# A change to a kernel

A Trainium2 kernel in raw Bass. Each change is traced through the code before it is run; then its result is given, and at the end why.

## The inputs

From the reference program:

~~~python
kernel_name = 'mk_recurrent_d2_jaxref_r8_bc4d9f'
~~~

The reference program's inputs, by name, type and shape:

~~~text
L0_attn_x: float32 [16, 256, 128]
L0_attn_gamma: float32 [128]
L0_attn_w_q: float32 [128, 1024]
L0_attn_w_kv: float32 [128, 2048]
L0_attn_null_kv: float32 [16, 4, 64]
L0_attn_q_scale: float32 [64]
L0_attn_k_scale: float32 [64]
L0_attn_w_out: float32 [1024, 128]
L0_ffn_gate_W: float32 [128, 8]
L0_ffn_gate_b: float32 [8]
L0_ffn_W1: float32 [8, 128, 512]
L0_ffn_b1: float32 [8, 512]
L0_ffn_W2: float32 [8, 512, 128]
L0_ffn_b2: float32 [8, 128]
L1_attn_Wq: float32 [128, 128]
L1_attn_Wk: float32 [128, 128]
L1_attn_Wv: float32 [128, 128]
L1_attn_Wfc: float32 [128, 128]
L1_attn_bfc: float32 [128]
L1_attn_gamma: float32 [128]
L1_attn_beta: float32 [128]
L1_ffn_Wg: float32 [128, 8]
L1_ffn_W1: float32 [8, 128, 512]
L1_ffn_b1: float32 [8, 512]
L1_ffn_W2: float32 [8, 512, 128]
L1_ffn_b2: float32 [8, 128]
~~~

## The kernel

This version passes the check below. Parts that the changes do not touch are left out, as marked.

~~~python
import concourse.bass as bass
from concourse import mybir
from contextlib import ExitStack
F32, I32 = mybir.dt.float32, mybir.dt.int32
ACT, ALU, AX = mybir.ActivationFunctionType, mybir.AluOpType, mybir.AxisListType
NB, N, D = 16, 256, 128
P = 128
T = NB * N
NT = T // P
H, DH = 16, 64
HC = H // 2
# ... lines 12 to 22 stand in the diff
EPS = 1e-5
NEG = -1e30
BIG = float(1 << 20)
RSQRT_MAGIC = float(0x5F3759DF)
NTHR = T // BLK
ROW = D + 1
FB = 5
NFILL = 12
FILL = 2 * ROW
YROWS = 64 * ROW
C_ID, C_TRI, C_NB, C_M1, C_W8, C_RS, C_THR, C_JJ = 0, 128, 256, 320, 576, 584, 840, 856
C_END = C_JJ + (NBLK1 + 1)
NPAIR = H // 2
NU, NQ = 12, 8
RING_USES = {
    0: ([("unit", 8, 1)], [("unit", 10, 1)]),
# ... lines 39 to 47 left out
def step_uses(b, g, part):
    more = min(2, NB - 1 - b) if isinstance(b, int) else 2
# ... lines 50 to 61 left out
    for _u in step_order(_b):
        RING_AT[_b, _u] = RING_START + len(RING_AT)
# ... lines 64 to 70 stand in the diff
    out_v = a["out"].rearrange("b (t p) d -> p (b t) d", p=P)
    ctx = ExitStack()
    with ctx:
        def sb(name, shape, dt=F32):
            return ctx.enter_context(nc.sbuf_tensor(name, shape, dt))
        def sem(name):
            return ctx.enter_context(nc.semaphore(name))
        bank = [ctx.enter_context(nc.psum_tensor(f"bank{i}", [P, 512], F32)) for i in range(8)]
        RING, SBANK, TBANK, MISC, OB = bank[0:2], bank[2:4], bank[4:6], bank[6], bank[7]
        const = sb("const", [P, C_END])
# ... lines 81 to 83 left out
        ones = sb("ones", [P, P])
        fill = sb("fill", [P, FILL])
# ... lines 86 to 96 left out
        VE, RSTD, T1, T2 = (small[:, 240 + 32 * i:272 + 32 * i] for i in range(4))
        G1W, G2W = small[:, 368:400], small[:, 400:432]
# ... lines 99 to 105 stand in the diff
        def take(n, rows=P):
            at[0] += n
            assert at[0] <= ARENA, at[0]
            return arena[0:rows, at[0] - n:at[0]]
        raw = take(2 * 4 * 512).rearrange("p (t n) -> p t n", t=2)
        sq = take(2 * 512).rearrange("p (i n) -> p i n", i=2)
        spare = take(1600)
# ... lines 113 to 159 left out
        LG = take(NT * E)
# ... lines 161 to 166 left out
        nm1, den1, rd1 = take(4), take(8), take(8)
        EQ, R1, R2 = (take(256) for _ in range(3))
# ... lines 169 to 178 stand in the diff
        OF = arena[:, O1:2 * FC1 - O1].rearrange("p (k n) -> p k n", k=2)[:, :, 0:NT * D].rearrange("p k (t d) -> p k t d", d=D)
        GA = arena[:, 0:2 * NT * D].rearrange("p (k t n) -> p k t n", k=2, t=NT)
        def ffn_buffers(wb, b2b, xb, hT, xbT, yb, idx):
            return (wb.rearrange("p (i n) -> p i n", i=NBUF), b2b.rearrange("p (i n) -> p i n", i=NBUF),
# ... lines 183 to 189 stand in the diff
                           RSf[:, 1536:1536 + SIZES[3]], RSf[:, 1536 + SIZES[3]:1536 + SIZES[3] + SIZES[4]],
                           RA[:, 0:SIZES[5]], RA[:, SIZES[5]:SIZES[5] + SIZES[6]])
        at[0] = FFN1_AT
# ... lines 193 to 198 stand in the diff
            "const_in", "x_in0", "x_in1", "x_in2", "gate_in", "gate1_in", "gamma_in", "wq_in", "wkv_in", "wq_scaled", "wkv_scaled", "nkp_in", "alibi_in", "lg_read", "nv_full", "nv_evac", "scales_in", "w_in", "zero_done", "xe_zero", "ones_ready", "c15_ready", "dve_step",
            "stats_ready", "xn_ready", "xn2_ready", "tok_T", "tok_evac", "tok2_T", "tok2_evac", "logits_full", "lg_evac", "mask_ready",
            "rank_full", "rank_evac", "scale_ready", "nk_ready", "nk_full", "nk_evac", "wqT_full", "wqT_evac", "wn_full", "wn_evac", "owner_ready", "slots_ready", "scattered",
# ... lines 202 to 209 left out
        class Chain:
            def __init__(self, eng, s):
                self.eng, self.s, self.n = eng, s, 0
            def __call__(self, ins):
                ins.then_inc(self.s, 1)
                self.n += 1
                self.eng.wait_ge(self.s, self.n)
# ... lines 217 to 230 left out
        def rsqrt(eng, link, out, x, t1, t2, seed=True, rounds=3):
# ... lines 232 to 256 left out
        def norm_twice(v, link, src, i0, n, stats=True):
# ... lines 258 to 280 left out
        def normalise_tiles(act, src, dst, i0, n, stats, done):
            act.wait_ge(S["stats_ready"], stats)
            for i in range(i0, i0 + n):
                act.activation(dst[:, i], src[:, i], ACT.Identity, bias=NMR[:, i:i + 1], scale=RSTD[:, i:i + 1])\
                   .then_inc(done, 1)
        te = lambda x: x.rearrange("p (t e) -> p t e", e=E)
        et = lambda x: x.rearrange("p (e t) -> p e t", e=E)
        cc = lambda lo, n: const[:, lo:lo + n]
        def masks(v, link, mem, M1):
            LG, EQ, TOT, INC, MX, KM, PZ, CNT, CMP = mem
# ... lines 291 to 297 left out
        def totals(v, mem, keep, before, total):
            TOT = mem[2]
# ... lines 300 to 303 left out
        def counts(v, link, mem):
            LG, EQ, TOT, INC, MX, KM, PZ, CNT, CMP = mem
# ... lines 306 to 331 stand in the diff
            link(v.tensor_tensor(te(EQ), te(M1), CNT[:, 24:32].unsqueeze(1).to_broadcast([P, NT, E]), ALU.mult))
            link(v.tensor_reduce(KM, te(EQ), AX.X, ALU.add))
# ... lines 334 to 337 left out
        def mask_part(v, link, g, k):
            t0, n = group_tiles(g)
# ... lines 340 to 355 left out
            if k == 4:
                link(v.tensor_tensor(eq, eq, w8, ALU.mult))
                link(v.tensor_reduce(km, eq, AX.X, ALU.max))
                v.tensor_tensor(M12[:, t0:t0 + n, 1], eq, up(km), ALU.is_equal).then_inc(S["mask_ready"], 1)
        def positions(v, link, g, ranked):
            t0, n = group_tiles(g)
# ... lines 362 to 366 left out
            v.tensor_scalar(slots[:, 1, t0:t0 + n], VAL[:, t0:t0 + n, 1], -1.0, None, ALU.mult).then_inc(S["slots_ready"], 1)
        def held(v, link):
            v.wait_ge(S["rank_evac"], 1 + len(GROUPS))
            v.tensor_copy(padtab, RUN[0:1, 0:E]).then_inc(S["pads_ready"], 1)
            link(v.tensor_scalar(CEN, cc(C_JJ, E), float(SPAN), float(CENTRE), ALU.mult, ALU.add))
            link(v.tensor_tensor(OFF, RUN[:, 0:E], CEN, ALU.subtract))
            link(v.scalar_tensor_tensor(out=SECOND, in0=RUN[:, E:2 * E], scalar=-1.0, in1=CEN, op0=ALU.add, op1=ALU.add))
# ... lines 374 to 395 stand in the diff
            up = lambda x: x.unsqueeze(2).to_broadcast([P, NT, E])
            if part == 0:
# ... lines 398 to 418 left out
        def scatter_rows(pool, layer, k, tiles, done):
# ... lines 420 to 426 stand in the diff
                with eng.Fori(0, n) as i:
                    for q in range(NBUF):
# ... lines 429 to 460 stand in the diff
                sp.wait_ge(S["filled"], 16 * (1 + NFILL + E))
            else:
# ... lines 463 to 511 stand in the diff
                if more >= 2:
                    turn(j + 2, (q + 2) % NBUF, i + (q + 2) // NBUF)
                if more >= 1:
                    up(j + 1, (q + 1) % NBUF, i + (q + 1) // NBUF)
                down(j, q)
            turn(0, 0, 0)
            turn(1, 1, 0)
# ... lines 519 to 525 stand in the diff
        def ffn_scalar(act, layer, nblk, base, counts):
            HB = bank[2:6]
            wb, hT, yb = FFNB[layer][0], FFNB[layer][3], FFNB[layer][5]
            def gelu(j, q, i):
# ... lines 530 to 574 stand in the diff
                    silu2(j - 1, (q + NBUF - 1) % NBUF)
                if more:
                    evac_x(j + 2, (q + 2) % NBUF, i + (q + 2) // NBUF)
                add_b2(j, q, i)
            evac_x(0, 0, 0)
            evac_x(1, 1, 0)
            for j in range(flat):
# ... lines 582 to 588 stand in the diff
            if not layer:
                silu2(nblk - 1, (nblk - 1) % NBUF)
        loads0 = (0,) * NBUF
        loads1 = tuple((NBLK0 + NBUF - 1 - q) // NBUF for q in range(NBUF))
# ... lines 593 to 599 stand in the diff
        SETS = [(0, 1), (2, 3), (4, 5), (6, 7)] + [(b,) for b in range(8, NB - 2)] + [(NB - 2, NB - 1)]
# ... lines 601 to 607 left out
        def _(sp):
# ... lines 609 to 612 left out
            sp.dma_start(gamma0, a["L0_attn_gamma"].unsqueeze(1)).then_inc(S["gamma_in"], 16)
            sp.dma_start(const[:, :], a["const"]).then_inc(S["const_in"], 16)
# ... lines 615 to 618 left out
            for h in range(2):
                sp.dma_start(qscale[64 * h:64 * h + 64], a["L0_attn_q_scale"].unsqueeze(1)).then_inc(S["scales_in"], 16)
                sp.dma_start(kscale[64 * h:64 * h + 64], a["L0_attn_k_scale"].unsqueeze(1)).then_inc(S["scales_in"], 16)
            load_x(2)
            sp.dma_start(gateb, a["L0_ffn_gate_b"].unsqueeze(0).to_broadcast([P, E])).then_inc(S["gate_in"], 16)
            sp.dma_start(gw0, a["L0_ffn_gate_W"]).then_inc(S["gate_in"], 16)
            sp.dma_start(nvT, a["nvT"]).then_inc(S["w_in"], 16)
            sp.dma_start(wo0, a["L0_attn_w_out"].rearrange("(c p) n -> p c n", p=P)).then_inc(S["w_in"], 16)
# ... lines 627 to 634 stand in the diff
                k = (last - i * n) // 16
                sp.dma_start(flat[i * n:i * n + 16 * k].rearrange("(p r) d -> p r d", p=16),
                             fill[0:16, :].unsqueeze(1).to_broadcast([16, k, FILL])).then_inc(S["filled"], 16)
# ... lines 638 to 676 left out
            sp.dma_start(gamma1, a["L1_attn_gamma"].unsqueeze(1)).then_inc(S["l1w_in"], 16)
            sp.dma_start(beta1, a["L1_attn_beta"].unsqueeze(1)).then_inc(S["l1w_in"], 16)
            sp.dma_start(bfc, a["L1_attn_bfc"].unsqueeze(0).to_broadcast([P, D])).then_inc(S["l1w_in"], 16)
# ... lines 680 to 695 left out
            for i in range(2):
                half = slice(i * NPAIR // 2, (i + 1) * NPAIR // 2)
# ... lines 698 to 715 left out
        def _(pool):
            pool.memset(fill[:, :], 0.0).then_inc(S["zero_done"], 1)
            pool.wait_ge(S["zero_done"], 1)
            pool.memset(fill[:, :].rearrange("p (r d) -> p r d", d=ROW)[:, :, D].bitcast(I32), 1 << 20).then_inc(S["zero_done"], 1)
            pool.memset(ones[:, :], 1.0).then_inc(S["ones_ready"], 1)
# ... lines 721 to 749 left out
            for k in range(2, 6):
                w = wqkv[:, 512 * k:512 * k + 512]
                pool.tensor_tensor(w, w, gamma0.to_broadcast([P, 512]), ALU.mult).then_inc(S["wkv_scaled"], 1)
# ... lines 753 to 755 left out
            def scale_out(b, p):
                last = isinstance(b, int) and b == NB - 1
# ... lines 758 to 784 left out
            def second_ids(g):
                t0, n = group_tiles(g)
# ... lines 787 to 793 left out
            def send_rows(g, k, lo=0, hi=None):
                t0, n = group_tiles(g)
# ... lines 796 to 800 left out
            def step(b, tiles=(), normalised=False, group=None, choice=0):
                p = b % 2
                tiles = list(tiles)
                if b + 1 < NB and not normalised:
                    normalise(b + 1)
                if b + 2 < NB:
                    squares(b + 2, lambda i: ring_use(b, ("unit", i, 2)), range(2))
                if b > FB + 1:
                    norm_root(b - FB - 2)
                if b:
                    scale_out(b - 1, 1 - p)
                for i in range(2, NQ):
                    if b + 2 < NB:
                        squares(b + 2, lambda i: ring_use(b, ("unit", i, 2)), (i,))
                    if group is not None:
                        send_rows(group, choice, *((i - 2, i - 1) if i < 6 else (2 * i - 8, 2 * i - 6)))
                    n = 1 + (i > 5)
                    scatter_rows(pool, 0, 0, tiles[:n], "scattered")
                    tiles = tiles[n:]
                    if b > FB and i >= 6:
                        residual0(b - FB - 1, i - 6)
# ... lines 822 to 834 left out
            def last_ids():
                t0, n = group_tiles(5)
# ... lines 837 to 839 left out
            def last_rows():
                t0, n = group_tiles(5)
                pool.wait_ge(S["copy_ids"], 1)
                pool.wait_ge(S["copied"], n)
                for i in range(n):
                    pool.indirect_dma_start(
                        xe[1][:, :], bass.IndirectOffsetOnAxis(ap=slots[:, 1, t0 + i:t0 + i + 1], axis=0), XNC[:, i, :], None,
                        bounds_check=NOROWS - 1, oob_is_err=False).then_inc(S["scattered"], 16)
# ... lines 848 to 870 left out
        def _(pe):
# ... lines 872 to 889 left out
            def ranks1(g, out):
                t0, n = group_tiles(g)
# ... lines 892 to 901 left out
            def turn1(m, out):
                t0, n = first_tile(m), 2 * len(SETS[m])
# ... lines 904 to 907 left out
            def logits1(m, out):
                t0, n = first_tile(m), 2 * len(SETS[m])
# ... lines 910 to 996 left out
            def step(b, p, i, more=2, before=True, flushed=False):
                g = RANK_STEP.get(b) if isinstance(b, int) else None
                def ring(c, part):
                    for use in step_uses(b, c, part):
                        if use == ("unit", 0, 2):
                            pe.wait_ge(S[f"xa_in{p}"], (i + 1) * 16)
                        ring_in(use, ring_bank(b, use), b, (p + use[2]) % 2)
                for c in range(NPAIR):
                    if c + 1 < NPAIR:
                        pe.wait_ge(S["ttr_done"], b * 16 + (2 * c + 2))
                        scores(p, c + 1)
                    elif more:
                        pe.wait_ge(S["ttr_done"], b * 16 + 16)
                        pe.wait_ge(S["ring_evac"], ring_use(b, ("qk", NQ - 1, 1)) + 1)
                        scores(1 - p, 0)
                    if c:
                        if isinstance(b, int) and b == 0 and c == 1:
                            pe.wait_ge(S["lg_read"], 1)
                        weigh(b, p, c - 1)
                    elif before and not flushed:
                        weigh(b - 1, 1 - p, NPAIR - 1)
                    ring(c, 0)
                    turn_p(b, c)
                    if c == 0 and before and not flushed:
                        turn_comb(b - 1)
                    if c == 3 and more:
                        if before:
                            pe.wait_ge(S["comb_evac"], b)
                        if g is not None:
                            pe.wait_ge(S["rank_evac"], 2 + g)
                        if isinstance(b, int) and b == 0:
                            pe.wait_ge(S["rank_evac"], 1)
                        null_scores(1 - p)
                    if c >= 4 and before:
                        if c == 4 and more:
                            pe.wait_ge(S["sn_step"], b * 3 + 4)
                        project(b - 1, 1 - p, (c - 4) // 2, c % 2)
                    ring(c, 1)
                    if isinstance(b, int) and b == 0 and c == 1:
                        ranks(M1_0, MISC[:, 0:256], MISC[:, 256:512])
                    if g is not None and c == 2:
                        pe.wait_ge(S["comb_evac"], b)
                        ranks1(g, MISC)
# ... lines 1040 to 1193 left out
        def _(act):
# ... lines 1195 to 1204 left out
            def tokens1(m, src):
                t0, n = first_tile(m), 2 * len(SETS[m])
                return act.activation(RSf[:, P * t0:P * (t0 + n)], src[:, 0:P * n], ACT.Copy)
            def logits1(m, src):
                t0, n = first_tile(m), 2 * len(SETS[m])
                return act.activation(LG[:, E * t0:E * (t0 + n)], src[:, 0:E * n], ACT.Copy)
            def ring_out(use, n_use, bnk, p):
                act.wait_ge(S["ring_full"], n_use + 1)
                src = RING[bnk]
# ... lines 1214 to 1251 left out
            def step(b, p, more=2, before=True, x1=None, first=False):
                def ring(c, part):
                    for use in step_uses(b, c, part):
                        ring_out(use, ring_use(b, use), ring_bank(b, use), (p + use[2]) % 2)
                for c in range(NPAIR):
                    if c == 0 and before:
                        out_evac(b - 1, 1 - p, 3)
                    elif c and c % 2 == 0:
                        out_evac(b, p, c // 2 - 1)
                    if c + 1 < NPAIR:
                        probs(b, p, c + 1, 0)
                    elif more:
                        probs(b + 1, 1 - p, 0, 0)
                    ring(c, 0)
                    if c + 1 < NPAIR:
                        probs(b, p, c + 1, 1)
                    elif more:
                        probs(b + 1, 1 - p, 0, 1)
                    if c == NPAIR - 1:
                        null_probs(b)
                    ring(c, 1)
                    if c == 4 and x1:
                        second_layer_norm(x1 - 1)
                    if first and c < 7:
                        first_norm(act, 4 + 4 * c, 4, 2)
# ... lines 1277 to 1338 left out
            def last_copy():
                t0, n = group_tiles(5)
                for i in range(n):
                    act.activation(XNC[:, i, 0:D], xr[:, t0 + i], ACT.Identity, bias=NMR[:, t0 + i:t0 + i + 1],
                                   scale=RSTD[:, t0 + i:t0 + i + 1]).then_inc(S["copied"], 1)
# ... lines 1344 to 1384 left out
        def _(v):
# ... lines 1386 to 1391 left out
            def seeds(a_):
                x, y, half = (m[:, :, :].rearrange("p t n -> p (t n)") for m in (ss, rn, xh))
# ... lines 1394 to 1451 left out
            def null_scores(b, p):
# ... lines 1453 to 1460 left out
                v.scalar_tensor_tensor(out=nsn[:, p], in0=snr, scalar=-1.0, in1=nbias, op0=ALU.mult,
                                       op1=ALU.subtract).then_inc(S["sn_step"], 1)
                v.wait_ge(S["sn_step"], b * 3 + 2)
                v.tensor_reduce(nmn[:, p], nsn[:, p].rearrange("p (h n) -> p h n", n=2), AX.X, ALU.min).then_inc(S["sn_step"], 1)
# ... lines 1465 to 1481 left out
            def null_sub(b, p):
                v.wait_ge(S["ttr_done"], b * 16 + 16)
                v.tensor_tensor(ntmp.rearrange("p (h n) -> p h n", n=2), nm[:, p].unsqueeze(2).to_broadcast([P, 2 * H, 2]),
                                nsn[:, p].rearrange("p (h n) -> p h n", n=2), ALU.subtract).then_inc(S["nsub_done"], 1)
            def denominators(b, p):
                v.wait_ge(S["pn_done"], b + 1)
                v.tensor_reduce(dsum, pn.rearrange("p (h n) -> p h n", n=2), AX.X, ALU.add).then_inc(S["den_step"], 1)
# ... lines 1489 to 1502 left out
            def fold_weights():
# ... lines 1504 to 1507 left out
                v.tensor_scalar(wturn[:, 3], wv1, T2[:, 0:1], None, ALU.subtract).then_inc(S["l1w_ready"], 1)
# ... lines 1509 to 1512 left out
            def norm_rows(m):
# ... lines 1514 to 1517 left out
                link(ins)
# ... lines 1519 to 1525 stand in the diff
                    if routing and c == 2:
                        totals(v, mem0, RANK0, MISC[:, 0:256], MISC[:, 256:512])
# ... lines 1528 to 1536 stand in the diff
                        rows_max(b, p, c + 1)
                    elif more:
# ... lines 1539 to 1588 left out
            first_logits()
# ... lines 1590 to 1596 stand in the diff
            token_ids().then_inc(S["ids_ready"], 1)
            v.tensor_scalar(RUN[:, 0:E], cc(C_JJ, E), float(SPAN), float(CENTRE), ALU.mult, ALU.add)
# ... lines 1599 to 1630 left out
            def behind(j):
# ... lines 1632 to 1688 left out
            positions(v, link, 5, MISC)
# ... lines 1690 to 1698 stand in the diff
            gate_powers(v, link)
# ... lines 1700 to 1747 left out
def kernel(**inputs):
# ... lines 1749 to 1756 left out
    for h in range(H):
        half = slice(DH * (h % 2), DH * (h % 2) + DH)
# ... lines 1759 to 1776 left out
~~~

## The check

Each version is built for the chip and then run in the instruction-level simulator with its race detector on. The run must end, and the outputs must be finite and agree with the reference within bounds. A version can fail by a data race, a semaphore race, a deadlock, NaN or inf, wrong values, a read of memory that it has not written, or a refusal by the build. The simulator fills memory that was never written with NaN and refuses most reads of bytes that still belong to an earlier tile.

## Change 1, to the kernel above

~~~diff
--- before.py
+++ after.py
@@ -12,11 +12,19 @@
 NNULL = 2
 E, DFF = 8, 512
 FC = DFF // P
-BLK = 256
+BLK = 128
+DBL = 2 * BLK
 CAP = 2 * 2 * T // E
-NBLK0 = (T + E * (BLK - 1)) // BLK
-NBLK1 = (2 * T + E * (BLK - 1)) // BLK
-SPAN, CENTRE = 2 * T + BLK, T
+UNITS_OF = ((T + E * (BLK - 1)) // BLK, (2 * T + E * (BLK - 1)) // BLK)
+NSMALL = E + 1
+NBIG = tuple((u - NSMALL) // 2 for u in UNITS_OF)
+NBLK0, NBLK1 = (n + NSMALL for n in NBIG)
+SMALL = ((5, 7, 9, 11, 13, 15, 17, 19, 23), tuple(range(7, 40, 4)))
+SMALL_OF_FOUR = ((1, 3), (3,))
+PERIOD = ((4, 19), (4, 39))
+assert all((u - NSMALL) % 2 == 0 for u in UNITS_OF) and (NBLK0, NBLK1) == (24, 40)
+NOROWS0 = UNITS_OF[0] * BLK
+SPAN, CENTRE = 2 * T + DBL, T
 NOROWS = E * SPAN
 NBUF = 4
 WCOLS = 2 * DFF + FC
@@ -64,7 +72,7 @@
 RING_ALL = RING_START + len(RING_AT)
 UNITS = [(0, 0), (0, 1), (0, 2), (0, 3), (1, 0), (1, 1), (1, 2), (1, 3), (0, 4), (0, 5), (1, 4), (1, 5)]
 def block_kernel(nc, a):
-    xe = (nc.dram_tensor("expert_rows0", (NBLK0 * BLK, ROW), F32).ap(), nc.dram_tensor("expert_rows1", (NOROWS + BLK, ROW), F32).ap())
+    xe = (nc.dram_tensor("expert_rows0", (NOROWS0 + DBL, ROW), F32).ap(), nc.dram_tensor("expert_rows1", (NOROWS + DBL, ROW), F32).ap())
     yt = (nc.dram_tensor("expert_out0", (T, D), F32).ap(), nc.dram_tensor("expert_out1", (YROWS, D), F32).ap())
     rdd = nc.dram_tensor("recip_rows", (H, N), F32).ap()
     x_v = a["L0_attn_x"].rearrange("b (t p) d -> p (b t) d", p=P)
@@ -99,7 +107,7 @@
         ST6 = small[:, 432:624].rearrange("p (n s) -> p n s", s=6)
         gw1, gw0 = small[:, 624:632], small[:, 632:640]
         slots = sb("slots", [P, 2, NT], I32)
-        owner = sb("owner", [1, NBLK1 + 1], I32)
+        owner = sb("owner", [1, NBLK1], I32)
         ARENA = 38840
         arena = sb("arena", [P, ARENA])
         at = [0]
@@ -169,10 +177,12 @@
         LIMS = take(512)
         KM, PZ = take(32), take(32)
         LIM, KEPT = take(2 * NT), take(2 * NT).rearrange("p (t k) -> p t k", k=2)
-        CEN, OFF, SECOND, N1, LIM2, N2, HELD, NBLK, BEND, BST, BASE, STEPS = (take(E) for _ in range(12))
+        CEN, OFF, SECOND, N1, LIM2, N2, HELD, BASE, UNI = (take(E) for _ in range(9))
         LIM16 = take(2 * E)
-        CMP, RSJ = take(320), take(NBLK1 + 1)
-        rowtab, padtab = take(NBLK1 + 1).bitcast(I32)[0:1, :], take(E).bitcast(I32)[0:1, :]
+        FX, UX, CGX, HALF = take(E + 1), take(E + 1), take(E + 1), take(2 * E)
+        FIRST, STEPS = take(2 * (E + 1)), take(2 * (E + 1))
+        CMP, RSJ = take(NBLK1 * (E + 1)), take(NBLK1)
+        rowtab1, padtab = take(NBLK1).bitcast(I32)[0:1, :], take(E).bitcast(I32)[0:1, :]
         XNC = take(4 * ROW).rearrange("p (t d) -> p t d", d=ROW)
         O1, FC1, FFN1_AT = 10784, 24128, 14880
         assert at[0] <= O1 and O1 + NT * D <= FFN1_AT and 2 * FC1 - O1 <= ARENA
@@ -183,7 +193,7 @@
                     xb.rearrange("p (i t n) -> p i t n", i=NBUF, t=2), hT.rearrange("p (i n) -> p i n", i=2),
                     xbT.rearrange("p (i n) -> p i n", i=2), yb.rearrange("p (i n) -> p i n", i=NBUF),
                     idx.bitcast(I32).rearrange("p (i n) -> p i n", i=NBUF))
-        SIZES = (NBUF * WCOLS, NBUF * D, NBUF * 2 * ROW, 2 * FC * BLK, 2 * BLK, NBUF * 2 * D, NBUF * 2)
+        SIZES = (NBUF * WCOLS, NBUF * D, NBUF * 2 * ROW, 2 * FC * DBL, 2 * DBL, NBUF * 2 * D, NBUF * 2)
         XNf = XN[:, :, :].rearrange("p t d -> p (t d)")
         RSf = RS_[:, :, :].rearrange("p t d -> p (t d)")
         FFN0 = ffn_buffers(XNf[:, 0:SIZES[0]], spare[:, 0:SIZES[1]], spare[:, SIZES[1]:SIZES[1] + SIZES[2]],
@@ -193,6 +203,15 @@
         FFN1 = ffn_buffers(*[take(n) for n in SIZES])
         assert at[0] <= FC1
         FFNB = (FFN0, FFN1)
+        t0 = [0]
+        def part(n):
+            t0[0] += n
+            assert t0[0] <= SIZES[1] + SIZES[2]
+            return spare[:, t0[0] - n:t0[0]]
+        TAB0 = [part(n) for n in (E + 1, E + 1, E + 1, 2 * E, E, 2 * (E + 1), 2 * (E + 1), max(E * NTHR, NBLK0 * (E + 1)), NBLK0)]
+        rowtab0 = spare[0:1, SIZES[1] + SIZES[2]:SIZES[1] + SIZES[2] + NBLK0].bitcast(I32)
+        rowtab = (rowtab0, rowtab1)
+        TAB = (TAB0, [FX, UX, CGX, HALF, UNI, FIRST, STEPS, CMP, RSJ])
         th = RA[:, SIZES[5] + SIZES[6]:SIZES[5] + SIZES[6] + 4 * D].rearrange("p (i n) -> p i n", i=2)
         LG0 = OT1[:, :, :].rearrange("p c n -> p (c n)")
         S = {n: sem(n) for n in (
@@ -306,26 +325,62 @@
             link(v.tensor_tensor_scan(INC, cc(C_RS, 256), TOT, 0.0, ALU.mult, ALU.add))
             link(v.tensor_copy(CNT[:, 0:8], et(INC)[:, :, NT - 1]))
             link(v.tensor_tensor(INC, INC, TOT, ALU.subtract))
-        def blocks(v, link, cnt, nblk, bend, bst, cmp):
-            cm = cmp[:, 0:E * NTHR].rearrange("p (e k) -> p e k", e=E)
-            link(v.tensor_tensor(cm, cnt.unsqueeze(2).to_broadcast([P, E, NTHR]),
-                                 cc(C_THR, NTHR).unsqueeze(1).to_broadcast([P, E, NTHR]), ALU.is_gt))
-            link(v.tensor_reduce(nblk, cm, AX.X, ALU.add))
-            link(v.tensor_tensor_scan(bend, ones[:, 0:E], nblk, 0.0, ALU.mult, ALU.add))
-            link(v.tensor_tensor(bst, bend, nblk, ALU.subtract))
-        NJ = NBLK1 + 1
-        def owners(v, link, layer, bend, cmp, tmp):
-            cj = cmp[0:1, 0:NJ * E].rearrange("p (j e) -> p j e", e=E)
-            link(v.tensor_tensor(cj, const[0:1, C_JJ:C_JJ + NJ].unsqueeze(2).to_broadcast([1, NJ, E]),
-                                 bend[0:1].unsqueeze(1).to_broadcast([1, NJ, E]), ALU.is_ge))
-            link(v.tensor_reduce(tmp, cj, AX.X, ALU.add))
-            link(v.tensor_scalar(tmp, tmp, float(E - 1), None, ALU.min))
-            v.tensor_copy(owner[:, :], tmp).then_inc(S["owner_ready"], 1)
+        def blocks(v, link, layer, held, nthr):
+            FX, UX, CGX, HALF, UNI, _, _, CMP, _ = TAB[layer]
+            cm = CMP[:, 0:E * nthr].rearrange("p (e k) -> p e k", e=E)
+            half = HALF.rearrange("p (e k) -> p e k", k=2)
+            v.memset(FX[:, 0:1], 0.0)
+            v.memset(UX[:, 0:1], 0.0)
+            link(v.tensor_tensor(cm, held.unsqueeze(2).to_broadcast([P, E, nthr]),
+                                 cc(C_THR, nthr).unsqueeze(1).to_broadcast([P, E, nthr]), ALU.is_gt))
+            link(v.tensor_reduce(half, cm.rearrange("p e (k two) -> p e two k", two=2), AX.X, ALU.add))
+            v.tensor_tensor_scan(FX[:, 1:E + 1], ones[:, 0:E], half[:, :, 1], 0.0, ALU.mult, ALU.add)
+            link(v.tensor_tensor(UNI, half[:, :, 0], half[:, :, 1], ALU.add))
+            v.tensor_scalar(FX[:, 1:E + 1], FX[:, 1:E + 1], float(NBIG[layer]), None, ALU.min)
+            link(v.tensor_tensor_scan(UX[:, 1:E + 1], ones[:, 0:E], UNI, 0.0, ALU.mult, ALU.add))
+            link(v.scalar_tensor_tensor(out=CGX, in0=FX, scalar=-2.0, in1=UX, op0=ALU.mult, op1=ALU.add))
+        def of_blocks(layer):
+            n, nb = NBLK0 if layer == 0 else NBLK1, NBIG[layer]
+            cj = TAB[layer][7][0:1, 0:n * (E + 1)].rearrange("p (j e) -> p j e", e=E + 1)
+            return nb, n, cj
+        def owners(v, link, layer):
+            FX, _, CGX, _, _, _, _, _, RSJ = TAB[layer]
+            nb, n, cj = of_blocks(layer)
+            v.memset(cj[:, :, 0:1], 1.0)
+            for lo, hi, ends in ((0, nb, FX), (nb, n, CGX)):
+                ins = v.tensor_tensor(cj[:, lo:hi, 1:E + 1], const[0:1, C_JJ:C_JJ + hi - lo].unsqueeze(2).to_broadcast([1, hi - lo, E]),
+                                      ends[0:1, 1:E + 1].unsqueeze(1).to_broadcast([1, hi - lo, E]), ALU.is_ge)
+            link(ins)
+            link(v.tensor_reduce(RSJ[0:1, 0:n], cj, AX.X, ALU.add))
+            v.tensor_scalar(owner[:, 0:n], RSJ[0:1, 0:n], -1.0, float(E - 1), ALU.add, ALU.min).then_inc(S["owner_ready"], 1)
             v.wait_ge(S["owner_ready"], layer + 1)
-            return cj
+        def tables(v, link, layer):
+            FX, UX, CGX, _, _, FIRST, STEPS, _, RSJ = TAB[layer]
+            nb, n, cj = of_blocks(layer)
+            first, steps = (x.rearrange("p (k e) -> p k e", k=2) for x in (FIRST, STEPS))
+            v.memset(first[:, :, 0:1], 0.0)
+            v.memset(steps[:, :, E:E + 1], BIG)
+            if layer:
+                v.scalar_tensor_tensor(out=first[:, 0, 1:E + 1], in0=FX[:, 0:E], scalar=-float(DBL), in1=BASE, op0=ALU.mult, op1=ALU.add)
+                link(v.scalar_tensor_tensor(out=first[:, 1, 1:E + 1], in0=FX[:, 1:E + 1], scalar=float(DBL), in1=BASE, op0=ALU.mult, op1=ALU.add))
+                link(v.scalar_tensor_tensor(out=first[:, 1, 1:E + 1], in0=UX[:, 0:E], scalar=-float(BLK), in1=first[:, 1, 1:E + 1], op0=ALU.mult, op1=ALU.add))
+            else:
+                v.tensor_scalar(first[:, 0, 1:E + 1], CGX[:, 0:E], float(BLK), None, ALU.mult)
+                link(v.tensor_scalar(first[:, 1, 1:E + 1], FX[:, 1:E + 1], float(DBL), None, ALU.mult))
+            link(v.tensor_tensor(steps[:, :, 0:E], first[:, :, 1:E + 1], first[:, :, 0:E], ALU.subtract))
+            for k, (lo, hi) in enumerate(((0, nb), (nb, n))):
+                ins = v.tensor_tensor(cj[:, lo:hi], cj[:, lo:hi], steps[0:1, k].unsqueeze(1).to_broadcast([1, hi - lo, E + 1]), ALU.mult)
+            link(ins)
+            link(v.tensor_reduce(RSJ[0:1, 0:n], cj, AX.X, ALU.add))
+            for lo, hi, size in ((0, nb, DBL), (nb, n, BLK)):
+                ins = v.scalar_tensor_tensor(out=RSJ[0:1, lo:hi], in0=const[0:1, C_JJ:C_JJ + hi - lo], scalar=float(size),
+                                             in1=RSJ[0:1, lo:hi], op0=ALU.mult, op1=ALU.add)
+            link(ins)
+            v.tensor_scalar(rowtab[layer][:, 0:n], RSJ[0:1, 0:n], float((NOROWS0, NOROWS)[layer]), None, ALU.min)\
+             .then_inc(S["tables_ready"], 1)
         def rows(v, link, mem, M1, before):
             LG, EQ, TOT, INC, MX, KM, PZ, CNT, CMP = mem
-            link(v.tensor_scalar(CNT[:, 24:32], CNT[:, 24:32], float(BLK), None, ALU.mult))
+            link(v.tensor_scalar(CNT[:, 24:32], TAB[0][1][:, 0:E], float(BLK), None, ALU.mult))
             link(v.tensor_tensor(te(LG), te(before), et(INC).rearrange("p e t -> p t e"), ALU.add))
             link(v.tensor_tensor(EQ, LG, M1, ALU.mult))
             link(v.tensor_reduce(PZ, te(EQ), AX.X, ALU.add))
@@ -374,22 +429,8 @@
             link(v.tensor_scalar(N1, OFF, float(CAP), None, ALU.min))
             link(v.tensor_scalar(LIM2, N1, -1.0, float(CAP), ALU.mult, ALU.add))
             link(v.tensor_tensor(N2, SECOND, LIM2, ALU.min))
+            v.tensor_tensor(BASE, CEN, N2, ALU.subtract)
             link(v.tensor_tensor(HELD, N1, N2, ALU.add))
-        def tables(v, link, k):
-            cj = CMP[0:1, 0:NJ * E].rearrange("p (j e) -> p j e", e=E)
-            if k == 0:
-                blocks(v, link, HELD, NBLK, BEND, BST, CMP)
-                owners(v, link, 1, BEND, CMP, RSJ[0:1])
-                return
-            link(v.scalar_tensor_tensor(out=BASE, in0=BST, scalar=-float(BLK), in1=CEN, op0=ALU.mult, op1=ALU.add))
-            link(v.tensor_tensor(BASE, BASE, N2, ALU.subtract))
-            v.memset(STEPS[:, E - 1:E], BIG)
-            link(v.tensor_tensor(STEPS[:, 0:E - 1], BASE[:, 1:E], BASE[:, 0:E - 1], ALU.subtract))
-            link(v.tensor_tensor(cj, cj, STEPS[0:1].unsqueeze(1).to_broadcast([1, NJ, E]), ALU.mult))
-            link(v.tensor_reduce(RSJ[0:1], cj, AX.X, ALU.add))
-            link(v.scalar_tensor_tensor(out=RSJ[0:1], in0=const[0:1, C_JJ:C_JJ + NJ], scalar=float(BLK), in1=RSJ[0:1], op0=ALU.mult, op1=ALU.add))
-            link(v.tensor_scalar(RSJ[0:1], RSJ[0:1], BASE[0:1, 0:1], float(NOROWS), ALU.add, ALU.min))
-            v.tensor_copy(rowtab, RSJ[0:1]).then_inc(S["tables_ready"], 1)
         def gate_powers(v, link):
             v.tensor_tensor(te(R2), te(LG), MX.unsqueeze(2).to_broadcast([P, NT, E]), ALU.subtract).then_inc(S["gate_exp"], 1)
         def gates(v, link, part):
@@ -420,7 +461,7 @@
             for i in tiles:
                 pool.indirect_dma_start(
                     xe[layer][:, :], bass.IndirectOffsetOnAxis(ap=slots[:, k, i:i + 1], axis=0), XN[:, i, :], None,
-                    bounds_check=(NBLK0 * BLK, NOROWS)[layer] - 1, oob_is_err=False).then_inc(S[done], 16)
+                    bounds_check=(NOROWS0, NOROWS)[layer] - 1, oob_is_err=False).then_inc(S[done], 16)
         def quads(eng, first, last, body):
             n = (last - first + 1) // NBUF
             if n > 0:
@@ -429,32 +470,50 @@
                         body(i * NBUF + (first + q), q, i + first // NBUF)
             for j in range(first + n * NBUF, last + 1):
                 body(j, j % NBUF, j // NBUF)
+        def single(layer, j, q):
+            return j in SMALL[layer] if isinstance(j, int) else q in SMALL_OF_FOUR[layer]
+        def entry(layer, j, q, i):
+            if isinstance(j, int):
+                k = sum(m < j for m in SMALL[layer])
+                return NBIG[layer] + k if j in SMALL[layer] else j - k
+            few = SMALL_OF_FOUR[layer]
+            k = sum(m < q for m in few)
+            if q in few:
+                return i * len(few) + (NBIG[layer] - len(few) + k)
+            return i * (NBUF - len(few)) + (len(few) + q - k)
+        def sends(layer, j, q, i):
+            before = layer * sum(16 if m in SMALL[0] else 32 for m in range(q, NBLK0, NBUF))
+            if isinstance(j, int):
+                return before + sum(16 if m in SMALL[layer] else 32 for m in range(q, j, NBUF))
+            n = 16 if q in SMALL_OF_FOUR[layer] else 32
+            return i * n + (before + 32 - n)
         def ffn_sync(sp, layer, nblk, base, scattered, first_rows=None):
             W, B2 = a[f"wp_{layer}"], a[f"b2_{layer}"]
             wb, b2b, xb = FFNB[layer][0:3]
-            def load_rows(j, q):
-                row = sp.value_load(rowtab[0:1, bass.ds(j, 1)], min_val=0, max_val=NOROWS) if layer else j * BLK
-                src = xe[layer][bass.ds(row, BLK), :].rearrange("(t p) d -> p t d", p=P)
-                sp.dma_start(xb[:, q], src).then_inc(S[f"rows_in{q}"], 16)
-            def load_weights(j, q):
-                e = sp.value_load(owner[0:1, bass.ds(j, 1)], min_val=0, max_val=E - 1)
+            def load_rows(j, q, i):
+                n = 1 if single(layer, j, q) else 2
+                row = sp.value_load(rowtab[layer][0:1, bass.ds(entry(layer, j, q, i), 1)], min_val=0, max_val=(NOROWS0, NOROWS)[layer])
+                src = xe[layer][bass.ds(row, n * BLK), :].rearrange("(t p) d -> p t d", p=P)
+                sp.dma_start(xb[:, q, 0:n], src).then_inc(S[f"rows_in{q}"], 16)
+            def load_weights(j, q, i):
+                e = sp.value_load(owner[0:1, bass.ds(entry(layer, j, q, i), 1)], min_val=0, max_val=E - 1)
                 sp.dma_start(wb[:, q], W[bass.ds(e, 1)].rearrange("e p n -> p (e n)")).then_inc(S[f"w_in{q}"], 16)
                 sp.dma_start(b2b[:, q], B2[bass.ds(e, 1)].to_broadcast([P, D])).then_inc(S[f"w_in{q}"], 16)
-            def step(j, q):
+            def step(j, q, i):
                 sp.wait_ge(S["xT_evac"], j + (base + 1))
-                load_rows(j + NBUF, q)
+                load_rows(j + NBUF, q, i + 1)
                 sp.wait_ge(S["ye_evac"], j + (base + 1))
-                load_weights(j + NBUF, q)
+                load_weights(j + NBUF, q, i + 1)
             if layer:
                 sp.wait_ge(S["pads_ready"], 1)
                 for e in range(E):
                     row = sp.value_load(padtab[0:1, e:e + 1], min_val=0, max_val=NOROWS)
-                    sp.dma_start(xe[1][bass.ds(row, BLK), :].rearrange("(p r) d -> p (r d)", p=P), fill[:, :]).then_inc(S["filled"], 16)
+                    sp.dma_start(xe[1][bass.ds(row, BLK), :], fill[:, 0:ROW]).then_inc(S["filled"], 16)
                 sp.wait_ge(S["ttr_done"], NB * 16)
                 sp.wait_ge(S["owner_ready"], 2)
                 for j in range(NBUF):
-                    load_weights(j, j)
-                sp.wait_ge(S["tables_ready"], 1)
+                    load_weights(j, j, 0)
+                sp.wait_ge(S["tables_ready"], 2)
                 sp.wait_ge(S["scattered"], scattered)
                 sp.wait_ge(S["first"], 16 * (NT - 4))
                 sp.wait_ge(S["first3"], 16 * 4)
@@ -463,49 +522,58 @@
                 sp.wait_ge(S["owner_ready"], 1)
                 sp.wait_ge(S["scattered"], scattered)
                 for j in range(NBUF):
-                    load_weights(j, j)
+                    load_weights(j, j, 0)
+                sp.wait_ge(S["tables_ready"], 1)
             for j in range(NBUF):
-                load_rows(j, j)
+                load_rows(j, j, 0)
             if first_rows is not None:
                 first_rows()
-            quads(sp, 0, nblk - NBUF - 1, lambda j, q, i: step(j, q))
+            last = PERIOD[layer][1] - NBUF
+            quads(sp, 0, last, step)
+            for j in range(last + 1, nblk - NBUF):
+                step(j, j % NBUF, j // NBUF)
         def ffn_send(pool, layer, nblk, base):
             yb, idx = FFNB[layer][5:7]
             def send(j, q, i):
                 pool.wait_ge(S["ye_evac" if layer else "y_ready"], j + (base + 1))
                 pool.sem_inc(S["send_seen"], 1)
-                for t in range(2):
+                for t in range(1 if single(layer, j, q) else 2):
                     pool.indirect_dma_start(
                         yt[layer][:, :], bass.IndirectOffsetOnAxis(ap=idx[:, q, t:t + 1], axis=0), yb[:, q, t * D:(t + 1) * D], None,
                         bounds_check=(1 + layer) * T - 1, oob_is_err=False).then_inc(S[f"sent{q}"], 16)
-            quads(pool, 0, nblk - 1, send)
+            first, last = PERIOD[layer]
+            for j in range(first):
+                send(j, j % NBUF, j // NBUF)
+            quads(pool, first, last, send)
+            for j in range(last + 1, nblk):
+                send(j, j % NBUF, j // NBUF)
         def all_sent(eng, layer):
             for q in range(NBUF):
-                n = (NBLK0 + NBUF - 1 - q) // NBUF + layer * ((NBLK1 + NBUF - 1 - q) // NBUF)
-                eng.wait_ge(S[f"sent{q}"], 32 * n)
+                eng.wait_ge(S[f"sent{q}"], sends(layer, (NBLK0, NBLK1)[layer], q, 0))
         def ffn_tensor(pe, layer, nblk, base, counts):
             XT, HB, YB = bank[0:2], bank[2:6], bank[6:8]
             wb, _, xb, hT, xbT, _, _ = FFNB[layer]
             def turn(j, q, i):
                 pe.wait_ge(S[f"rows_in{q}"], (i + (counts[q] + 1)) * 16)
-                for t in range(2):
+                for t in range(1 if single(layer, j, q) else 2):
                     mm = pe.transpose(XT[q % 2][:, t * P:(t + 1) * P], xb[:, q, t, 0:D], ident)
                 mm.then_inc(S["xT_full"], 1)
             def up(j, q, i):
                 pe.wait_ge(S["xT_evac"], j + (base + 1))
                 pe.wait_ge(S[f"w_in{q}"], (i + (counts[q] + 1)) * 32)
+                n = BLK if single(layer, j, q) else DBL
                 for c in range(FC):
-                    mm = pe.matmul(HB[2 * (q % 2) + c // 2][:, (c % 2) * BLK:(c % 2 + 1) * BLK],
-                                   wb[:, q, c * P:(c + 1) * P], xbT[:, q % 2, :], start=True, stop=True)
+                    mm = pe.matmul(HB[2 * (q % 2) + c // 2][:, (c % 2) * DBL:(c % 2) * DBL + n],
+                                   wb[:, q, c * P:(c + 1) * P], xbT[:, q % 2, 0:n], start=True, stop=True)
                 mm.then_inc(S["h_full"], 1)
             def down(j, q):
                 p = q % 2
                 pe.wait_ge(S["gelu_done"], j + (base + 1))
                 if base or not isinstance(j, int) or j >= 2:
                     pe.wait_ge(S["ye_evac"], j + (base - 1))
-                for t in range(2):
+                for t in range(1 if single(layer, j, q) else 2):
                     for c in range(FC):
-                        mm = pe.matmul(YB[p][:, t * D:(t + 1) * D], hT[:, p, c * BLK + t * P:c * BLK + (t + 1) * P],
+                        mm = pe.matmul(YB[p][:, t * D:(t + 1) * D], hT[:, p, c * DBL + t * P:c * DBL + (t + 1) * P],
                                        wb[:, q, DFF + c * D:DFF + (c + 1) * D], start=(c == 0), stop=(c == FC - 1))
                 mm.then_inc(S["ye_full"], 1)
             def step(j, q, i, more=2):
@@ -519,7 +587,7 @@
             up(0, 0, 0)
             for j in range(NBUF):
                 step(j, j, 0)
-            m = (nblk - 2) // NBUF * NBUF
+            m = (PERIOD[layer][1] - 1) // NBUF * NBUF
             quads(pe, NBUF, m - 1, step)
             for j in range(m, nblk):
                 step(j, j % NBUF, j // NBUF, more=min(2, nblk - 1 - j))
@@ -530,45 +598,57 @@
                 p = q % 2
                 act.wait_ge(S["h_full"], j + (base + 1))
                 act.wait_ge(S[f"w_in{q}"], (i + (counts[q] + 1)) * 32)
+                n = BLK if single(layer, j, q) else DBL
                 for c in range(FC):
-                    ins = act.activation(hT[:, p, c * BLK:(c + 1) * BLK], HB[2 * p + c // 2][:, (c % 2) * BLK:(c % 2 + 1) * BLK],
+                    ins = act.activation(hT[:, p, c * DBL:c * DBL + n], HB[2 * p + c // 2][:, (c % 2) * DBL:(c % 2) * DBL + n],
                                          ACT.Gelu, bias=wb[:, q, 2 * DFF + c:2 * DFF + c + 1])
                 ins.then_inc(S["gelu_done"], 1)
             def half_tanh(j, q, first=False):
                 act.wait_ge(S["ye_evac"], j + 1)
                 if not first:
                     act.wait_ge(S["y_ready"], j - 1)
-                act.activation(th[:, q % 2, :], yb[:, q, :], ACT.Tanh, scale=0.5).then_inc(S["tanh_done"], 1)
+                n = D if single(layer, j, q) else 2 * D
+                act.activation(th[:, q % 2, 0:n], yb[:, q, 0:n], ACT.Tanh, scale=0.5).then_inc(S["tanh_done"], 1)
             def both(j, q, i):
                 gelu(j, q, i)
                 half_tanh(j - 1, (q + NBUF - 1) % NBUF)
             if layer:
-                quads(act, 0, nblk - 1, gelu)
+                for j in range(NBUF):
+                    gelu(j, j, 0)
+                quads(act, NBUF, nblk - 1, gelu)
             else:
                 gelu(0, 0, 0)
-                for j in range(1, NBUF):
-                    gelu(j, j, 0)
-                    half_tanh(j - 1, j - 1, j < 3)
-                quads(act, NBUF, nblk - 1, both)
+                for j in range(1, 2 * NBUF):
+                    gelu(j, j % NBUF, j // NBUF)
+                    half_tanh(j - 1, (j - 1) % NBUF, j < 3)
+                quads(act, 2 * NBUF, PERIOD[0][1], both)
+                for j in range(PERIOD[0][1] + 1, nblk):
+                    both(j, j % NBUF, j // NBUF)
                 half_tanh(nblk - 1, (nblk - 1) % NBUF)
-        def ffn_vector(v, layer, nblk, base, counts, flat=NBUF, behind=None):
+        def ffn_vector(v, layer, nblk, base, counts, flat=2 * NBUF, behind=None):
             XT, YB = bank[0:2], bank[6:8]
             _, b2b, xb, _, xbT, yb, idx = FFNB[layer]
             def evac_x(j, q, i):
                 v.wait_ge(S["xT_full"], j + (base + 1))
                 if layer or not isinstance(j, int) or j >= NBUF:
-                    v.wait_ge(S[f"sent{q}"], (i + counts[q]) * 32)
-                v.tensor_copy(idx[:, q, :], xb[:, q, :, D].bitcast(I32))
-                v.tensor_copy(xbT[:, q % 2, :], XT[q % 2][:, 0:BLK]).then_inc(S["xT_evac"], 1)
+                    v.wait_ge(S[f"sent{q}"], sends(layer, j, q, i))
+                n = 1 if single(layer, j, q) else 2
+                v.tensor_copy(idx[:, q, 0:n], xb[:, q, 0:n, D].bitcast(I32))
+                v.tensor_copy(xbT[:, q % 2, 0:n * BLK], XT[q % 2][:, 0:n * BLK]).then_inc(S["xT_evac"], 1)
             def add_b2(j, q, i):
                 v.wait_ge(S["ye_full"], j + (base + 1))
                 v.wait_ge(S[f"w_in{q}"], (i + (counts[q] + 1)) * 32)
-                v.tensor_tensor(yb[:, q, :].rearrange("p (t d) -> p t d", t=2),
-                                YB[q % 2][:, 0:2 * D].rearrange("p (t d) -> p t d", t=2),
-                                b2b[:, q].unsqueeze(1).to_broadcast([P, 2, D]), ALU.add).then_inc(S["ye_evac"], 1)
+                if single(layer, j, q):
+                    ins = v.tensor_tensor(yb[:, q, 0:D], YB[q % 2][:, 0:D], b2b[:, q], ALU.add)
+                else:
+                    ins = v.tensor_tensor(yb[:, q, :].rearrange("p (t d) -> p t d", t=2),
+                                          YB[q % 2][:, 0:2 * D].rearrange("p (t d) -> p t d", t=2),
+                                          b2b[:, q].unsqueeze(1).to_broadcast([P, 2, D]), ALU.add)
+                ins.then_inc(S["ye_evac"], 1)
             def silu2(j, q):
                 v.wait_ge(S["tanh_done"], j + 1)
-                v.scalar_tensor_tensor(out=yb[:, q, :], in0=th[:, q % 2, :], scalar=1.0, in1=yb[:, q, :], op0=ALU.add,
+                n = D if single(layer, j, q) else 2 * D
+                v.scalar_tensor_tensor(out=yb[:, q, 0:n], in0=th[:, q % 2, 0:n], scalar=1.0, in1=yb[:, q, 0:n], op0=ALU.add,
                                        op1=ALU.mult).then_inc(S["y_ready"], 1)
             def step(j, q, i, more=True):
                 if not layer and not (isinstance(j, int) and j == 0):
@@ -582,7 +662,7 @@
                 step(j, j % NBUF, j // NBUF)
                 if behind is not None:
                     behind(j)
-            m = (nblk - 2) // NBUF * NBUF
+            m = (PERIOD[layer][1] - 1) // NBUF * NBUF
             quads(v, flat, m - 1, step)
             for j in range(m, nblk):
                 step(j, j % NBUF, j // NBUF, more=j + 2 < nblk)
@@ -593,7 +673,7 @@
         M1_0 = LG0[:, 256 * 2:256 * 3]
         mem0 = [LG0[:, 0:256], LG0[:, 256:512], LG0[:, 768:1024], LG0[:, 1024:1280], LG0[:, 1280:1312], LG0[:, 1312:1344],
                 LG0[:, 1344:1376], LG0[:, 1376:1440], LG0[:, 1440:1760]]
-        CNT0, CMP0 = mem0[7:9]
+        CNT0 = mem0[7]
         RANK0 = LG0[:, 1760:2016]
         xr = RA[:, :].rearrange("p (t d) -> p t d", d=D)
         XPART = (0, 4, 16, NT)
@@ -627,8 +707,8 @@
             sp.dma_start(alibi, a["alibi"]).then_inc(S["alibi_in"], 16)
             sp.wait_ge(S["zero_done"], 2)
             sp.dma_start(xe[0].rearrange("r d -> (r d)").rearrange("(p r d) -> p r d", p=64, d=FILL),
-                         fill[0:64, :].unsqueeze(1).to_broadcast([64, NBLK0 * BLK // 128, FILL])).then_inc(S["xe_zero"], 16)
-            sp.dma_start(xe[1][NOROWS:NOROWS + BLK, :].rearrange("(p r) d -> p (r d)", p=P), fill[:, :]).then_inc(S["filled"], 16)
+                         fill[0:64, :].unsqueeze(1).to_broadcast([64, (NOROWS0 + DBL) // 128, FILL])).then_inc(S["xe_zero"], 16)
+            sp.dma_start(xe[1][NOROWS:NOROWS + DBL, :].rearrange("(p r) d -> p (r d)", p=P), fill[:, :]).then_inc(S["filled"], 16)
             def fill_part(i):
                 flat, n = yt[1].rearrange("r d -> (r d)").rearrange("(r d) -> r d", d=FILL), 336
                 last = flat.shape[0] if i == NFILL - 1 else (i + 1) * n
@@ -1519,7 +1599,7 @@
                 for i in range(i0, i0 + n):
                     ins = v.bn_aggr(MV[:, i], ST6[:, i])
                 ins.then_inc(S["rows_known"], 1)
-            def step(b, p, more=2, routing=False, before=True, flushed=False, x1=None):
+            def step(b, p, more=2, routing=False, late=False, before=True, flushed=False, x1=None):
                 for c in range(NPAIR):
                     if routing and c == 0:
                         masks(v, link, mem0, M1_0)
@@ -1528,9 +1608,11 @@
                         v.wait_ge(S["ones_ready"], 1)
                         counts(v, link, mem0)
                     if routing and c == 4:
-                        blocks(v, link, CNT0[:, 0:8], CNT0[:, 8:16], CNT0[:, 16:24], CNT0[:, 24:32], CMP0)
-                    if routing and c == 5:
-                        owners(v, link, 0, CNT0[:, 16:24], CMP0, mem0[1][0:1, 0:NJ])
+                        blocks(v, link, 0, CNT0[:, 0:8], NTHR)
+                    if late and c == 2:
+                        owners(v, link, 0)
+                    if late and c == 3:
+                        tables(v, link, 0)
                     if routing and c == 6:
                         rows(v, link, mem0, M1_0, RANK0)
                     if c + 1 < NPAIR:
@@ -1590,7 +1672,7 @@
             v.wait_ge(S["alibi_in"], 16)
             rows_max(0, 0, 0)
             step(0, 0, routing=True, before=False)
-            step(1, 1)
+            step(1, 1, late=True)
             pairs(v, 2, FB, step)
             comb_out(FB)
             ffn_vector(v, 0, NBLK0, 0, loads0)
@@ -1690,9 +1772,10 @@
             held(v, link)
             residual(7)
             rows_max1(10)
-            tables(v, link, 0)
+            blocks(v, link, 1, HELD, CAP // BLK)
             residual(8)
             rows_max1(11)
+            owners(v, link, 1)
             tables(v, link, 1)
             residual(9)
             rows_max1(12)
~~~

### Trace

1. Hunks in order.
 - Constants: BLK 256→128, DBL=256, block counts NBIG/NSMALL, SMALL and PERIOD tables, NOROWS0.
 - DRAM `xe[0]`, `xe[1]`: tail of DBL rows.
 - `owner` becomes [1, NBLK1].
 - Arena: new FX, UX, CGX, HALF, FIRST, UNI; STEPS, CMP, RSJ are moved, and `rowtab` becomes `rowtab1`.
 - SIZES use DBL. TAB0 and `rowtab0` are placed in `spare`.
 - `blocks`, `owners`, `tables` rewritten for both layers; `rows` takes UX.
 - `held` also makes BASE.
 - FFN sync, send, tensor, scalar and vector loops: one-tile and two-tile blocks, `sends` counts for `sent{q}`.
 - Fills resized; pads are 128 rows.
 - Vector `step` gains `late`; layer 1 calls `blocks`, `owners`, `tables`.

2. Constants. UNITS_OF[0] = (4096+8·127)//128 = 5112//128 = 39; UNITS_OF[1] = 9208//128 = 71. NBIG = (15, 31), so NBLK = (24, 40), and the assert holds. NOROWS0 = 39·128 = 4992. C_END = 856+41 = 897. `NTHR = T // BLK` is an untouched line but moves from 16 to 32.

3. Block indices, layer 0. Small blocks are 5, 7, …, 19, 23.
 - Looped j=5: q=1, i=1, `few`=(1,3), entry 1·2+(15−2+0) = 15, the first small entry. j=7 gives 16.
 - j=4: 1·2+(2+0−0) = 4. j=6: 2+(2+2−1) = 5; the direct form gives 6−1 = 5.
 - Last looped trip j=19: i=4, q=3, entry 8+13+1 = 22; the direct form gives 15+7 = 22.
 - j=23: 15+8 = 23, the last entry.
 - Layer 1, j=7: i=1, entry 1+30 = 31; j=39: i=9, entry 39.

 The maps close.

4. Send counts. Layer 0, j=5: before it on q=1 only block 1 was sent, 32; the formula gives 1·16+(0+32−16) = 32. j=9: 48 both ways. Block 21 (q=1) is big and lies outside PERIOD, so its integer branch is taken; 32+4·16 = 96 precedes it. For layer 1, `before` adds all of layer 0 for that q. `evac_x` is called with j+2 up to the flat part: with flat=8, j=7 reaches integer 9; the loop then starts at 8 and calls j+2=10, within the period. These close.

5. Banks. `up` writes `HB[...][:, (c % 2)*DBL : +n]`: n ≤ 256, two per 512-column bank, no crossing. `XT` takes 256 columns and `YB` 256. `gelu` reads the same offsets. A one-tile block writes `xb[:, q, 0:1]`, and turn, idx, xbT, yb and send all use the first tile only, so no unwritten half is read.

6. Could the layer 0 weight load overwrite live tables? TAB0 offsets: FX 0, UX 9, CGX 18, HALF 27, UNI 43, FIRST 51, STEPS 69, CMP 87 (256 wide), RSJ 343, end 367. All lie under `spare[:, 0:SIZES[1]]`, which is `b2b` (512). `load_weights(j, j, 0)` runs after `owner_ready` 1 and `scattered`, but before `wait_ge(S["tables_ready"], 1)`. `tables(v, link, 0)` runs at `step(1, 1, late=True)`, c=3. Of the printed waits, only the full `scattered` count stands between, and the Pool step waits that would tie it to Vector step 1 are partly left out. This stays a possible fault only. `rowtab0` lies past SIZES[1]+SIZES[2], clear of these loads.

7. Who writes the thresholds that `blocks` reads? Layer 0 is `blocks(v, link, 0, CNT0[:, 0:8], NTHR)` with nthr=32. It reads `cc(C_THR, nthr)` = const columns 840..871. The offsets line stands unchanged: `C_THR, C_JJ = ..., 840, 856`. Only 16 columns separate the two tables. Columns 856..871 are therefore also C_JJ entries 0..15, which `owners` reads as `const[0:1, C_JJ:C_JJ + hi - lo]`, and which `cc(C_JJ, E)` scales by SPAN as expert numbers. In the earlier version NTHR was 16 and ended exactly at 856. Layer 1 asks CAP // BLK = 2048//128 = 16 and fits.

8. Can one set of values serve both? The threshold for k=16 must be 2048, while the first C_JJ entry must be 0. It cannot. The host code that fills `const` is left out, so both write orders are followed.

9. Order one: C_JJ values stand in 856..871. The comparison `held > const` for k=16..31 then tests count > 0..15. An expert with about 512 tokens gets 16 extra trues, eight in each half after the `(k two)` reduction. With count 520, true units are k=0..4, so even 3 and odd 2 become 11 and 10, and UNI is 21 instead of 5. Successive UX values are about 0, 21, 42, …, 147.
 - `rows` uses UX·128 as the expert start: expert 2 begins near 42·128 = 5376, above NOROWS0−1 = 4991.
 - The scatter has `bounds_check=(NOROWS0, NOROWS)[layer] - 1, oob_is_err=False`, so those rows are dropped in silence. About six of eight experts lose their tokens.

10. Order two: thresholds stand in 856..871, so C_JJ entries are 2048, 2176, …. In `owners` every comparison is true and the owner becomes 7. In `tables` the product 256·2048 plus steps passes NOROWS0, and `ALU.min` clamps each row to 4992, the zeroed tail whose index is `1 << 20`. Every block is then a pad block and no real token is sent.

11. What does a lost token leave behind? Layer 0 is sized by T, one row per token, and its only printed writer of `yt[0]` is the `send` scatter by the row's index. The printed fill, `fill_part`, covers `yt[1]` alone; `xe_zero` covers `xe[0]`. Pad rows carry 1<<20, above the bound T−1, and write nothing. So thousands of rows of `expert_out0` stay unwritten, which the simulator holds as NaN, and the layer 0 residual must take the expert output for every token. If a left-out line did fill `yt[0]`, the result would instead be finite and wrong.

12. Does this stop any engine? Semaphore counts do not depend on the routed values: dropped indirect rows still belong to DMAs that increment by 16, and block counts are static. In layer 0 the `value_load` bounds are kept by the clamps: owner 0..7, row at most 4992 with 256 tail rows in `xe[0]`. No hang follows, and in layer 0 no out-of-bounds access. A host fill whose shape fails to fit, such as a 32-wide array into 16 columns, would be a refusal, but that line is left out.

13. Remaining places.
 - Pads: 128 rows of ROW from `fill[:, 0:ROW]`, with column D holding 1<<20, are consistent.
 - `xe_zero`: 5248 rows over 64 partitions give 82 rows, 41 FILLs each, and 5248//128 = 41. It agrees.
 - In `blocks`, FX is scanned, then the linked UNI op waits, and only then is FX clamped; Vector to Vector order holds by that wait. The Trainium skill warns that a same-engine read after write needs such a wait.

14. Weighing. The overlap of 32 thresholds with C_JJ is certain on every schedule and corrupts layer 0 routing whichever table was written last; the `b2b` over TAB0 overlap is only possible. Both fill orders leave `yt[0]` rows unwritten, so the forecast is NaN, with finite wrong values as the next likeliest form.

Verdict before the run: it produces NaN or inf (chance of passing: 6 in 100).

### Result

The version produced NaN or inf.

~~~text
NonfiniteError: expert_out0 has 28160 nan elements, 42.96875%
~~~

## Trying a fix

Steps 7, 9 and 11 found it: 28160 elements are 220 rows of `D`, and the percentage implies 512 rows read from `expert_out0`. Some rows arrived, so `C_JJ` values survived beyond column 856. Comparing scaled counts with that table needs neither overlapping thresholds nor more SBUF.

~~~diff
--- before.py
+++ after.py
@@ -332,6 +332,7 @@
             v.memset(FX[:, 0:1], 0.0)
             v.memset(UX[:, 0:1], 0.0)
-            link(v.tensor_tensor(cm, held.unsqueeze(2).to_broadcast([P, E, nthr]),
-                                 cc(C_THR, nthr).unsqueeze(1).to_broadcast([P, E, nthr]), ALU.is_gt))
+            link(v.tensor_scalar(UNI, held, 1.0 / BLK, None, ALU.mult))
+            link(v.tensor_tensor(cm, UNI.unsqueeze(2).to_broadcast([P, E, nthr]),
+                                 cc(C_JJ, nthr).unsqueeze(1).to_broadcast([P, E, nthr]), ALU.is_gt))
             link(v.tensor_reduce(half, cm.rearrange("p e (k two) -> p e two k", two=2), AX.X, ALU.add))
             v.tensor_tensor_scan(FX[:, 1:E + 1], ones[:, 0:E], half[:, :, 1], 0.0, ALU.mult, ALU.add)
~~~

Division by 128 is exact, so `held / BLK > k` is the intended test for all 32 values of k, and `C_JJ` has 41 entries. `UNI` is free until its later write, and both uses are linked. Unit totals then fit 39 and 71. The patch rests on the left-out host fill keeping 0, 1, 2 and so on in `C_JJ` on every partition, which is likely. A race or a layer 1 fault could still have been hidden. Chance of passing: 77 in 100.

The patched version passed the check.

The pass bears out the cause: only the threshold source and the matching scale of the counts changed, so `C_JJ` holds usable values on all partitions. The patched version was not run on a chip. The patch cures the fault and keeps the change whole; it adds one linked Vector operation per `blocks` call. `NTHR` stays 32 beside a 16-column slot. The forecast's guess about the host fill, marked as likely, held.

## Why change 1 failed

A packed constant tile protects a table only while its length stays within the gap to the next offset. Before the change `T // BLK` was 4096/256 = 16, so the thresholds ended exactly at column 856, where `C_JJ` begins. The offsets are literals, while the table length follows `BLK`.

A chip would also lose tokens, reading whatever those DRAM rows held instead of the simulator's NaN.

The trace in hindsight. The forecast was right. Step 7 decided it by setting 32 thresholds against 16 columns; step 11 turned lost tokens into unwritten `expert_out0` rows.

The result excludes step 10's order, since 292 of the 512 rows read are finite. Step 9 assumed about 512 tokens per expert; the actual counts are not printed, so its "six of eight" remains untested, and the message covers only that read. Step 11's doubt about a hidden fill of `yt[0]` is settled for the rows that came back NaN. Step 6's doubt about `b2b` over TAB0 rested on left-out waits; the patched version keeps that placement and passes.

To carry over. When a block size changes, recompute each table length derived from it against hard-coded column offsets in a packed constant tile, including lines the diff does not touch.
